# A change to a kernel

A Trainium2 kernel in raw Bass. Each change is traced through the code before it is run; then its result is given, and at the end why.

## The inputs

From the reference program:

~~~python
kernel_name = 'mk_gps_d1_gnn_r32_7830a0'
~~~

The reference program's inputs, by name, type and shape:

~~~text
x: float32 [3125, 256]
src: int32 [53125]
dst: int32 [53125]
edge_type_64: int32 [53125]
L0_gnn_query_emb: float32 [256]
L0_gnn_Wq: float32 [256, 256]
L0_gnn_bq: float32 [256]
L0_gnn_Wk: float32 [256, 256]
L0_gnn_bk: float32 [256]
L0_gnn_Wv: float32 [256, 256]
L0_gnn_bv: float32 [256]
L0_gnn_rel_w: float32 [64, 64]
L0_gnn_Wo: float32 [256, 256]
L0_gnn_bo: float32 [256]
L0_gnn_gamma: float32 [256]
L0_gnn_beta: float32 [256]
L0_mix_Wq: float32 [256, 256]
L0_mix_Wkv: float32 [512, 256]
L0_mix_Wproj: float32 [256, 256]
L0_mix_bproj: float32 [256]
L0_ffn_gate_w: float32 [256, 8]
L0_ffn_gate_b: float32 [8]
L0_ffn_W1: float32 [8, 256, 512]
L0_ffn_b1: float32 [8, 512]
L0_ffn_W2: float32 [8, 512, 256]
L0_ffn_b2: float32 [8, 256]
~~~

## The kernel

This version passes the check below. Parts that the changes do not touch are left out, as marked.

~~~python
from contextlib import ExitStack
# ... lines 2 to 7 stand in the diff
AX = mybir.AxisListType
P = 128
N = 3125
C = 256
NT = (N + P - 1) // P
E_REAL = 53125
ET = (E_REAL + P - 1) // P
H, D = 4, 64
NREL = 64
MD = 32
NS = ET + NT - 1
SC = 4
SP_ = NS // SC
G = 4
NG = NS // G
UN = 10
RG = 5
BIG = 1.0e30
EPS = 1.0e-5
# ... lines 27 to 29 left out
class Seq:
    def __init__(self, eng, sem, base=0, per=None):
        self.eng, self.sem, self.base, self.n, self.per = eng, sem, base, 0, per
    def __call__(self, ins):
        ins.then_inc(self.sem, 1)
        self.n += 1
        self.eng.wait_ge(self.sem, self.base + self.n)
    def close(self):
        assert self.per is None or self.n == self.per, (self.n, self.per)
def wait(eng, sem, count):
# ... lines 40 to 59 stand in the diff
            sp.dma_start(WQM[:, :, :], d["m_WqT"].rearrange("(k p) n -> p k n", p=P)).then_inc(s_ld, 16)
            for j, n in enumerate(("g_bq", "g_bk", "g_bv")):
# ... lines 62 to 77 stand in the diff
            v.memset(T["onesr"][:, :], 1.0).then_inc(s_one, 1)
            v.memset(T["zero"][:, :], 0.0).then_inc(s_one, 1)
            v.wait_ge(s_id, 3)
            q(v.tensor_copy(T["iota_f"][:, :], T["iota_i"][:, :]))
            q(v.tensor_copy(T["iota_p"][:, :], T["iota_pi"][:, :]))
# ... lines 83 to 149 stand in the diff
            pe.wait_ge(s_ld, 160)
# ... lines 151 to 182 stand in the diff
def phase_steps(nc, sem, T, d):
    s_ld, s_v, s_io, s_pe, s_cp, s_g, s_st, s_rdy, s_tr, s_ev = (sem("st_" + n) for n in
        ("loads", "vector", "iota", "products", "copied", "gathered", "stored", "ready", "transposed", "evac"))
    EI, rows, DL = T["EI"], T["rows"], T["DL"]
    with nc.Block() as block:
        @block.sync
        def _(sp):
# ... lines 190 to 197 stand in the diff
            pool.iota(T["t_i"][0:1, :], [[1, ET]], base=0, channel_multiplier=0).then_inc(s_io, 1)
            pool.iota(T["s_i"][:, :], [[SP_, SC]], base=0, channel_multiplier=1).then_inc(s_io, 1)
            pool.wait_ge(s_cp, 1)
            for c in range(SC):
                pool.indirect_dma_start(EI[0:SP_, c, :], None, d["edges"], bass.IndirectOffsetOnAxis(ap=T["tI"][0:SP_, c:c + 1], axis=0)).then_inc(s_g, 16)
        @block.vector
        def _(v):
            q = Seq(v, s_v)
            v.wait_ge(s_ld, 16)
# ... lines 207 to 210 left out
            q(v.tensor_copy(T["st"][0:1, :], T["t_i"][0:1, :]))
            v.tensor_tensor(T["st"][0:1, 1:ET], T["st"][0:1, 1:ET], T["hi"][0:1, 0:ET - 1], ALU.add).then_inc(s_rdy, 1)
            q(v.tensor_copy(T["s_f"][:, :], T["s_i"][:, :]))
            v.wait_ge(s_pe, 1)
            for c in range(SC):
                q(v.tensor_scalar(T["junk"][:, :], T["ps_a"][:, 0:ET], T["s_f"][:, c:c + 1], None, ALU.is_le, ALU.add,
                                  accum_out=T["cnt"][:, c:c + 1]))
            q(v.tensor_scalar(T["cnt"][:, :], T["cnt"][:, :], -1.0, None, ALU.add))
            q(v.tensor_tensor(T["bS"][:, :], T["s_f"][:, :], T["cnt"][:, :], ALU.subtract))
# ... lines 220 to 226 stand in the diff
                q(v.tensor_copy(DL[0:R, c, :], EI[0:R, c, 0:P]))
                q(v.tensor_scalar(DL[0:R, c, :], DL[0:R, c, :], T["b128"][0:R, c:c + 1], -1.0, ALU.subtract, ALU.max))
                q(v.tensor_scalar(DL[0:R, c, :], DL[0:R, c, :], float(P), None, ALU.min))
                q(v.tensor_scalar(T["valid"][0:R, c, :], DL[0:R, c, :], 0.0, None, ALU.is_ge))
                q(v.tensor_scalar(T["junk"][0:R, 0:P], DL[0:R, c, :], float(P), None, ALU.is_lt))
                q(v.tensor_tensor(T["valid"][0:R, c, :], T["valid"][0:R, c, :], T["junk"][0:R, 0:P], ALU.mult))
                for nb, pen in ((1, "penf"), (2, "penb")):
                    q(v.tensor_tensor(T[pen][0:R, c, :], EI[0:R, c, 0:P], EI[0:R, c, nb * P:(nb + 1) * P], ALU.not_equal))
                    q(v.tensor_tensor(T[pen][0:R, c, :], T[pen][0:R, c, :], T["valid"][0:R, c, :], ALU.mult))
# ... lines 236 to 242 stand in the diff
            q(v.tensor_copy(T["DC"][:, :], T["ps_b"][:, 0:NS]))
        @block.tensor
        def _(pe):
            pe.wait_ge(s_rdy, 1)
            pe.matmul(T["ps_a"][:, 0:ET], T["onesr"][0:1, :], T["st"][0:1, :], start=True, stop=True).then_inc(s_pe, 1)
            pe.wait_ge(s_v, 12)
            for c in range(SC):
                m = pe.transpose(T["ps_a"][0:1, c * SP_:(c + 1) * SP_], T["bS"][0:SP_, c:c + 1], T["ident"][0:SP_, 0:SP_])
# ... lines 251 to 264 left out
def feed_indices(a, T, ixs, s_ix, s_used):
    def group(j, u):
        g = UN * j + u
        wait(a, s_used, g - RG + 1)
        a.copy(ixs[:, u % RG, :], T["SRC"][:, bass.ds(g * G, G)]).then_inc(s_ix, 1)
    each_group(a, group)
def gather_rows(pool, table, ixs, rows, s_ix, s_g):
    def group(j, u):
        pool.wait_ge(s_ix, UN * j + u + 1)
        pool.nop(nofuse=True)
        for k in range(G):
            c0 = ((u % RG) * G + k) * C
            pool.indirect_dma_start(rows[:, c0:c0 + C], None, table,
                                    bass.IndirectOffsetOnAxis(ap=ixs[:, u % RG, k:k + 1], axis=0)).then_inc(s_g[u % RG][k], 16)
# ... lines 279 to 281 left out
def phase_scores(nc, sem, T, d):
    s_bc = [sem(f"sc_rows{h}") for h in range(2)]
    s_g = [[sem(f"sc_gathered{h}{k}") for k in range(G)] for h in range(RG)]
    s_ix, s_oh, s_q, s_ku, s_pr, s_done, s_ld, s_rel = (sem("sc_" + n) for n in
        ("indices", "onehots", "products", "modified", "multiplied", "reduced", "loads", "relations"))
    with nc.Block() as block:
        @block.sync
        def _(sp):
            sp.dma_start(T["rel"][:, :], d["g_rel_w"]).then_inc(s_ld, 16)
            def group(j, u):
                g, h = UN * j + u, u % 2
                wait(sp, s_oh, 2 * g - 2)
                sp.dma_start(T["dlb"][:, h, :], d["dl_rows"][bass.ds(g * G, G), :].rearrange("s e -> (s e)").unsqueeze(0).broadcast_to([P, G * P])).then_inc(s_bc[h], 16)
                sp.dma_start(T["tyb"][:, h, :], d["ty_rows"][bass.ds(g * G, G), :].rearrange("s e -> (s e)").unsqueeze(0).broadcast_to([NREL, G * P])).then_inc(s_bc[h], 16)
            each_group(sp, group)
        @block.scalar
        def _(a):
            feed_indices(a, T, T["ixs"], s_ix, s_ku)
        @block.gpsimd
        def _(pool):
# ... lines 302 to 352 stand in the diff
    R, B = SP_, SC * H
    ST, SX, F, penL, LR, E4, CR = (T[n] for n in ("ST", "SX", "F", "penL", "LR", "E4", "CR"))
    S4 = T["S"][:, :].rearrange("p (c s h) -> p c h s", c=SC, h=H)
    def flat(t):
        return t[0:R, :, :].rearrange("p b e -> p (b e)")
    def by_head(pen):
        return pen[0:R, :, :].unsqueeze(2).broadcast_to([R, SC, H, P])
    with nc.Block() as block:
        @block.tensor
        def _(pe):
# ... lines 363 to 366 left out
            for w in range(2):
# ... lines 368 to 371 left out
                m.then_inc(s_e, 1)
# ... lines 373 to 376 left out
            pe.wait_ge(s_x, 1)
# ... lines 378 to 382 left out
        def _(a):
            a.wait_ge(s_in, 1)
            a.activation(ST[0:R, :, :], ST[0:R, :, :], ACT.Exp).then_inc(s_x, 1)
        @block.vector
        def _(v):
# ... lines 388 to 392 left out
            def direction(w, src, out, pen, edge, end, order):
# ... lines 394 to 398 left out
                v.tensor_copy(LR[0:R, 1, :].rearrange("p (c h) -> p c h", h=H),
                              T["rp"][0:R, :].unsqueeze(2).broadcast_to([R, SC, H])).then_inc(s_lr, 1)
                v.wait_ge(s_e, w + 1)
                q(v.tensor_copy(T["E2"][0:H, :, :], T["ps_e"][0:H, :, 0:NS]))
                if w == 0:
                    q(v.tensor_tensor_scan(E4[0:H, :], T["E2"][0:H, 1, :], T["E2"][0:H, 0, :], -BIG, ALU.add, ALU.max))
                    q(v.memset(CR[0:H, 0:1], -BIG))
                    v.tensor_copy(CR[0:H, 1:NS], E4[0:H, 0:NS - 1]).then_inc(s_c, 1)
                else:
                    q(v.tensor_tensor_scan(E4[0:H, ::-1], T["E2"][0:H, 1, ::-1], T["E2"][0:H, 0, ::-1], -BIG, ALU.add, ALU.max))
                    q(v.memset(CR[0:H, NS - 1:NS], -BIG))
                    v.tensor_copy(CR[0:H, 0:NS - 1], E4[0:H, 1:NS]).then_inc(s_c, 1)
# ... lines 411 to 417 left out
            v.tensor_tensor(flat(ST), flat(ST), flat(SX), ALU.subtract).then_inc(s_in, 1)
# ... lines 419 to 421 left out
def phase_aggregate(nc, sem, T, d):
    s_g = [[sem(f"ag_gathered{h}{k}") for k in range(G)] for h in range(RG)]
    s_ix, s_oh, s_w, s_o, s_acc = (sem("ag_" + n) for n in ("indices", "onehots", "weighted", "products", "added"))
    A = C + H
    with nc.Block() as block:
# ... lines 427 to 433 left out
        def _(pe):
            def group(j, u):
                g, h = UN * j + u, u % 2
                pe.wait_ge(s_oh, (g + 1) * G)
                pe.wait_ge(s_w, g + 1)
                wait(pe, s_acc, (g - 1) * G + 1)
                for k in range(G):
# ... lines 441 to 443 left out
                    pe.matmul(o[:, C:A], lhs, T["S"][:, bass.ds((g * G + k) * H, H)], start=True, stop=True).then_inc(s_o, 1)
            each_group(pe, group)
        @block.vector
        def _(v):
            v.memset(T["ACC"][:, :], 0.0).then_inc(s_acc, 1)
            def weigh(j, u):
                g, h = UN * j + u, u % 2
                wait(v, s_o, (g - 1) * G)
                for k in range(G):
                    v.tensor_scalar(T["PM"][:, h, k, :], T["iota_f"][:, :], T["DC"][:, bass.ds(g * G + k, 1)], None, ALU.is_equal).then_inc(s_oh, 1)
                for k in range(G):
                    v.wait_ge(s_g[u % RG][k], landed(j, u))
                v.tensor_tensor(T["WV"][:, h, :].rearrange("p (x d) -> p x d", d=D),
                                T["VG"][:, (u % RG) * G * C:(u % RG + 1) * G * C].rearrange("p (x d) -> p x d", d=D),
# ... lines 458 to 468 stand in the diff
                weigh(0, u)
                add(0, u - 1)
            with v.Fori(1, NG // UN, 1) as j:
                weigh(j, 0)
                add(j - 1, UN - 1)
                for u in range(1, UN):
                    weigh(j, u)
                    add(j, u - 1)
            add(NG // UN - 1, UN - 1)
def phase_combine(nc, sem, T, d):
    s_ld, s_w, s_vt, s_i, s_v, s_c, s_pe, s_ct, s_m, s_a, s_t, s_tc, s_y, s_q, s_sq, s_g, s_xf, s_nd, s_ra, s_gl = (sem("cb_" + n) for n in
        ("loads", "weights", "v_rows", "iota", "vector", "context", "context_turned", "context_copied", "mix_matrix", "scalar",
         "turned", "turned_copied", "rows", "mixed", "variance", "gates", "normed", "denominators", "reciprocals", "logits"))
    A = C + H
    X, rstd, nmr, QT, ACC, Y = (T[n] for n in ("X", "rstd", "nmr", "QT", "ACC", "Y"))
    CH = [(n0, min(512, NT * P - n0)) for n0 in range(0, NT * P, 512)]
    with nc.Block() as block:
        @block.sync
        def _(sp):
            sp.dma_start(T["Wo"][:, :, :], d["g_Wo"].rearrange("(k p) n -> p k n", p=P)).then_inc(s_ld, 16)
            sp.dma_start(T["WP"][:, :, :], d["m_WprojT"].rearrange("(k p) n -> p k n", p=P)).then_inc(s_ld, 16)
            sp.dma_start(T["GW"][:, :, :], d["f_gate_w"].rearrange("(k p) n -> p k n", p=P)).then_inc(s_ld, 16)
            for j, n in enumerate(("g_bo", "m_bproj")):
                sp.dma_start(T["brow2"][0:1, j * C:(j + 1) * C], d[n].rearrange("(a n) -> a n", a=1)).then_inc(s_ld, 16)
            sp.dma_start(T["gbrow"][0:1, :], d["f_gate_b"].rearrange("(a n) -> a n", a=1)).then_inc(s_ld, 16)
            for n in ("gamma", "beta"):
                sp.dma_start(T[n][:, :], d["g_" + n].rearrange("(a n) -> a n", a=1).broadcast_to([P, C])).then_inc(s_ld, 16)
            def rows(i):
                wait(sp, s_vt, i)
                sp.dma_start(T["Vt"][:, :], d["vtab"][bass.ds(i * P, P), :]).then_inc(s_w, 16)
# ... lines 499 to 502 left out
        def _(pool):
            pool.iota(T["bd_o"][:, :], [[0, P]], base=0, channel_multiplier=1).then_inc(s_i, 1)
            pool.iota(T["rank_i"][:, :], [[-1, NEXP]], base=NEXP, channel_multiplier=0).then_inc(s_i, 1)
            pool.iota(T["bd_e"][:, :], [[1, P]], base=0, channel_multiplier=0).then_inc(s_i, 1)
        @block.vector
        def _(v):
# ... lines 509 to 514 left out
            for a in range(2):
                q(v.tensor_scalar(T["KS"][:, a, :], T["BD"][:, :], T["CTX"][:, a, P:P + 1], None, ALU.mult))
                v.tensor_tensor(T["CB"][:, a, :], T["CTX"][:, a, 0:P], T["BD"][:, :], ALU.mult).then_inc(s_c, 1)
# ... lines 518 to 521 left out
            for j, (a, n0, w) in enumerate([(a, n0, w) for a in range(2) for n0, w in CH]):
                v.wait_ge(s_nd, j + 1)
                wait(v, s_ra, j)
                q(v.tensor_scalar(T["dv"][:, 0:w], T["ps_d"][:, j % 2, 0:w], 1e-6, None, ALU.max))
                q(v.reciprocal(T["dv"][:, 0:w], T["dv"][:, 0:w]))
                v.tensor_tensor(QT[:, a, n0:n0 + w], QT[:, a, n0:n0 + w], T["dv"][:, 0:w], ALU.mult).then_inc(s_ra, 1)
            n0 = q.n
# ... lines 529 to 534 left out
            def head(i):
                q = Seq(v, s_v, i * 11 + n0, 11)
                acc = ACC[:, bass.ds(i * A, A)]
# ... lines 538 to 545 left out
                v.tensor_tensor(m3, m3, T["dn"][:, :].unsqueeze(2).broadcast_to([P, H, D]), ALU.mult).then_inc(s_vt, 1)
# ... lines 547 to 552 left out
                v.tensor_tensor(x, x, T["ps_y"][:, C:2 * C], ALU.add).then_inc(s_q, 1)
# ... lines 554 to 558 left out
            def inverse_deviation(k):
                mv = T["mv2"][:, :].rearrange("p (t a) -> p t a", a=2)
                v.tensor_scalar(rstd[:, :], mv[:, :, 1], EPS, None, ALU.add).then_inc(s_sq, 1)
                v.wait_ge(s_a, k)
# ... lines 563 to 582 left out
            def last(i):
                v.wait_ge(s_t, i + NT)
                v.tensor_scalar(T["xn2"][:, :], X[:, bass.ds(i, 1), :].rearrange("p a c -> p (a c)"), rstd[:, bass.ds(i, 1)], nmr[:, bass.ds(i, 1)],
                                ALU.mult, ALU.add).then_inc(s_xf, 1)
# ... lines 587 to 634 left out
        def _(pe):
# ... lines 636 to 648 left out
            def head(i):
                pe.wait_ge(s_vt, i + 1)
                pe.transpose(T["ps_t2"][:, 0, :], T["msg"][:, 0:P], T["ident"][:, :])
                pe.transpose(T["ps_t2"][:, 1, :], T["msg"][:, P:C], T["ident"][:, :]).then_inc(s_t, 1)
                pe.wait_ge(s_tc, 2 * i + 2)
                wait(pe, s_q, i)
# ... lines 655 to 659 left out
                pe.matmul(T["ps_y"][:, C:2 * C], T["onesr"][0:1, :], T["brow2"][0:1, C:2 * C], start=False, stop=True).then_inc(s_y, 1)
# ... lines 661 to 663 left out
            def gates(i):
                pe.wait_ge(s_xf, i + 1)
                pe.transpose(T["ps_t2"][:, 0, :], T["xn2"][:, 0:P], T["ident"][:, :])
                pe.transpose(T["ps_t2"][:, 1, :], T["xn2"][:, P:C], T["ident"][:, :]).then_inc(s_t, 1)
                pe.wait_ge(s_tc, 2 * NT + 2 * i + 2)
                wait(pe, s_g, i)
                for k in range(2):
                    pe.matmul(T["ps_y"][:, 0:NEXP], T["mT"][:, k, :], T["GW"][:, k, :], start=(k == 0), stop=False)
                pe.matmul(T["ps_y"][:, 0:NEXP], T["onesr"][0:1, :], T["gbrow"][0:1, :], start=False, stop=True).then_inc(s_gl, 1)
# ... lines 673 to 676 left out
def phase_experts(nc, sem, T, d):
    s_w = [sem(f"ex_weights{h}") for h in range(2)]
    s_b, s_h, s_hg, s_y, s_acc, s_ct, s_cc, s_o = (sem("ex_" + n) for n in
# ... lines 680 to 683 left out
    X, XF = T["X"], T["XF"]
    with nc.Block() as block:
        @block.sync
        def _(sp):
# ... lines 688 to 695 left out
            for t in range(NT):
                r = min(P, N - t * P)
                sp.dma_start(d["out"][t * P:t * P + r, :], X[0:r, t, :]).then_inc(s_o, 16)
            sp.wait_ge(s_o, 16 * NT)
        @block.tensor
        def _(pe):
            pe.wait_ge(s_b, 16)
            for t in range(NT):
                if t:
                    pe.wait_ge(s_cc, t)
                pe.transpose(T["ps_w"][0:NEXP, 0:P], T["CW"][:, t, :], T["ident"][:, :]).then_inc(s_ct, 1)
# ... lines 707 to 736 left out
        def _(a):
            for t in range(NT):
                a.wait_ge(s_ct, t + 1)
                a.copy(T["cT"][0:NEXP, :], T["ps_w"][0:NEXP, 0:P]).then_inc(s_cc, 1)
            for e in range(NEXP):
                a.wait_ge(s_w[e % 2], 48 * (e // 2 + 1))
                def chunk(j):
                    g = e * NCH + j
                    a.wait_ge(s_y, g * TC + NT)
                    for m in range(HC):
                        a.wait_ge(s_h, g * HC + m + 1)
                        a.activation(T["HT"][:, m, :].rearrange("p (w n) -> p w n", w=2), T["ps_h"][:, m % 2, :, 0:CW_ // 2], ACT.Gelu,
                                     bias=T["b1"][:, e % 2, m:m + 1]).then_inc(s_hg, 1)
# ... lines 750 to 753 left out
        def _(v):
            for t in range(NT):
                v.wait_ge(s_y, t + 1)
                v.tensor_tensor(X[:, t, :], X[:, t, :], T["ps_o2"][:, 0, 0:C], ALU.add).then_inc(s_acc, 1)
            for e in range(NEXP):
                with v.Fori(0, NCH, 1) as j:
                    for t in range(TC):
                        n = (e * NCH + j) * TC + t
                        v.wait_ge(s_y, n + 1 + NT)
                        v.wait_ge(s_acc, n + NT)
                        x = X[:, bass.ds(j * TC + t, 1), :].rearrange("p a c -> p (a c)")
                        v.scalar_tensor_tensor(out=x, in0=T["ps_o2"][:, t % 2, 0:C], scalar=T["CW"][:, bass.ds(j * TC + t, 1), e:e + 1].rearrange("p a b -> p (a b)"),
                                               in1=x, op0=ALU.mult, op1=ALU.add).then_inc(s_acc, 1)
DRAM_IN = ["x", "edges", "g_query", "g_Wq", "g_bq", "g_Wk", "g_bk", "g_Wv", "g_bv", "g_rel_w", "g_Wo", "g_bo", "g_gamma",
           "g_beta", "m_WqT", "m_WkvT", "m_WprojT", "m_bproj", "f_gate_w", "f_gate_b", "f_W1", "f_b1", "f_W2", "f_b2"]
# ... lines 769 to 776 stand in the diff
        T = {}
        def sbuf(stack, spec):
            for n, (shape, dt) in spec.items():
                T[n] = stack.enter_context(nc.sbuf_tensor(n, list(shape), dt))
        def psum(stack, spec):
            for n, (shape, dt) in spec.items():
                T[n] = stack.enter_context(nc.psum_tensor(n, list(shape), dt))
        sbuf(ctx, {"X": ((P, NT, C), F32), "rstd": ((P, NT), F32), "nmr": ((P, NT), F32), "QT": ((P, 2, NT * P), F32),
                   "CTX": ((P, 2, P + 1), F32), "iota_f": ((P, P), F32), "iota_p": ((P, 1), F32), "ident": ((P, P), F32),
# ... lines 786 to 813 stand in the diff
            with ExitStack() as ph:
                sbuf(ph, {"ST": ((P, SC * H, P), F32), "SX": ((P, SC * H, P), F32), "F": ((P, SC * H, P), F32),
                          "penL": ((P, SC * H, P), F32), "LR": ((P, 2, SC * H), F32), "rp": ((P, SC), F32),
                          "E2": ((H, 2, NS), F32), "E4": ((H, NS), F32), "CR": ((H, NS), F32), "inj": ((P, SC * H), F32)})
                psum(ph, {"ps_s": ((P, SC, 512), F32), "ps_e": ((P, 2, 512), F32), "ps_c2": ((P, SC * H), F32)})
                phase_softmax_weights(nc, sem, T, d)
            with ExitStack() as ph:
                sbuf(ph, {"VG": ((P, RG * G * C), F32), "WV": ((P, 2, G * C), F32), "PM": ((P, 2, G, P), F32), "ixv": ((P, RG, G), I32)})
                psum(ph, {"ps_o": ((P, 2 * G, 512), F32)})
                phase_aggregate(nc, sem, T, d)
            if dbg == "S":
                s_o = sem("s_o")
                with nc.Block() as block:
                    @block.sync
                    def _(sp):
                        sp.dma_start(d["out_S"], T["S"][:, :]).then_inc(s_o, 16)
                        sp.dma_start(d["out_A"], T["ACC"][:, :]).then_inc(s_o, 16)
# ... lines 831 to 833 left out
        with ExitStack() as ph:
# ... lines 835 to 843 left out
            phase_combine(nc, sem, T, d)
        with ExitStack() as ph:
# ... lines 846 to 848 left out
            phase_experts(nc, sem, T, d)
# ... lines 850 to 883 left out
~~~

## The check

Each version is built for the chip and then run in the instruction-level simulator with its race detector on. The run must end, and the outputs must be finite and agree with the reference within bounds. A version can fail by a data race, a semaphore race, a deadlock, NaN or inf, wrong values, a read of memory that it has not written, or a refusal by the build. The simulator fills memory that was never written with NaN and refuses most reads of bytes that still belong to an earlier tile.

## Change 1, to the kernel above

~~~diff
--- before.py
+++ after.py
@@ -2,6 +2,7 @@
 import concourse.bass as bass
 from concourse import mybir
 F32 = mybir.dt.float32
+BF16 = mybir.dt.bfloat16
 I32 = mybir.dt.int32
 ALU = mybir.AluOpType
 ACT = mybir.ActivationFunctionType
@@ -40,20 +41,30 @@
     if isinstance(count, int) and count <= 0:
         return
     eng.wait_ge(sem, count)
+def each_tile(eng, body):
+    body(0, 0)
+    with eng.Fori(0, (NT - 1) // 2, 1) as j:
+        body(2 * j + 1, 1)
+        body(2 * j + 2, 0)
+def load_values(nc, engine, ap, high):
+    return nc.values_load_multi_w_load_instructions(ap, engines=(engine,), min_val=0, max_val=high,
+                                                    skip_runtime_bounds_check_because="the step list holds node blocks only")[1]
 def phase_project(nc, sem, T, d):
-    s_ld, s_x, s_v, s_a, s_t, s_tc, s_mm = (sem(n) for n in
-        ("pj_loads", "pj_x", "pj_vector", "pj_scalar", "pj_transposed", "pj_xnT", "pj_products"))
-    s_id, s_one, s_kv, s_ctx, s_e, s_sq, s_xn, s_kvb, s_k, s_mn, s_ev = (sem(n) for n in
-        ("pj_iota", "pj_const", "pj_kv_stored", "pj_context", "pj_exp", "pj_sqrt", "pj_xn", "pj_kv_ready", "pj_k", "pj_min", "pj_evac"))
+    s_ld, s_x, s_id, s_one, s_v, s_sq, s_a, s_p = (sem("pj_" + n) for n in
+        ("loads", "x", "iota", "constants", "vector", "variance", "deviation", "pool"))
+    s_xn, s_t, s_tc, s_mm, s_r, s_e, s_vb, s_k, s_qf, s_q3, s_kvb, s_ctx = (sem("pj_" + n) for n in
+        ("normed", "turned", "turned_copied", "products", "negative_part", "exp", "v_copied", "evacuated", "q_ready", "q_split",
+         "kv_ready", "context"))
+    s_kv = [sem(f"pj_kv_stored{h}") for h in range(2)]
     X, W, WQM, rstd, nmr = T["X"], T["W"], T["WQM"], T["rstd"], T["nmr"]
-    stats, xnb, xnT, kvb, mn, ex, kb, vb = (T[n] for n in ("stats", "xnb", "xnT", "kvb", "mn", "ex", "kb", "vb"))
-    ps_t, ps_n, ps_q, ps_c = T["ps_t"], T["ps_n"], T["ps_q"], T["ps_c"]
-    NLOAD = 8 + 4 + 1
+    xnb, xnT, kvb, ex, kb, vb, qf = (T[n] for n in ("xnb", "xnT", "kvb", "ex", "kb", "vb", "qf"))
+    ps_t, ps_n, ps_c = T["ps_t"], T["ps_n"], T["ps_c"]
+    XQ = 5
     with nc.Block() as block:
         @block.sync
         def _(sp):
-            for t in range(0, NT, 5):
-                sp.dma_start(X[:, t:t + 5, :], d["x"][t * P:(t + 5) * P, :].rearrange("(t p) c -> p t c", p=P)).then_inc(s_x, 16)
+            for t in range(0, NT, NT // XQ):
+                sp.dma_start(X[:, t:t + NT // XQ, :], d["x"][t * P:(t + NT // XQ) * P, :].rearrange("(t p) c -> p t c", p=P)).then_inc(s_x, 16)
             for j, n in enumerate(("g_Wq", "g_Wk", "g_Wv")):
                 sp.dma_start(W[:, :, j * C:(j + 1) * C], d[n].rearrange("(k p) n -> p k n", p=P)).then_inc(s_ld, 16)
             sp.dma_start(W[:, :, 3 * C:5 * C], d["m_WkvT"].rearrange("(k p) n -> p k n", p=P)).then_inc(s_ld, 16)
@@ -62,16 +73,35 @@
                 sp.dma_start(T["brow"][0:1, j * C:(j + 1) * C], d[n].rearrange("(a n) -> a n", a=1)).then_inc(s_ld, 16)
             for k in range(2):
                 sp.dma_start(T["qe"][:, k:k + 1], d["g_query"][k * P:(k + 1) * P].rearrange("(p a) -> p a", a=1)).then_inc(s_ld, 16)
-            with sp.Fori(0, NT, 1) as i:
+            def store(i, h):
                 sp.wait_ge(s_kvb, 2 * i + 2)
-                sp.dma_start(d["ktab"][bass.ds(i * P, P), :], kvb[:, 0:C]).then_inc(s_kv, 16)
-                sp.dma_start(d["vtab"][bass.ds(i * P, P), :], kvb[:, C:2 * C]).then_inc(s_kv, 16)
-            sp.wait_ge(s_kv, 32 * NT)
+                sp.dma_start(d["ktab"][bass.ds(i * P, P), :], kvb[:, h, 0:C]).then_inc(s_kv[h], 16)
+                sp.dma_start(d["vtab"][bass.ds(i * P, P), :], kvb[:, h, C:2 * C]).then_inc(s_kv[h], 16)
+            each_tile(sp, store)
+            for h in range(2):
+                sp.wait_ge(s_kv[h], 32 * ((NT + 1 - h) // 2))
         @block.gpsimd
         def _(pool):
             pool.iota(T["iota_i"][:, :], [[1, P]], base=0, channel_multiplier=0).then_inc(s_id, 1)
             pool.iota(T["iota_pi"][:, :], [[1, 1]], base=0, channel_multiplier=1).then_inc(s_id, 1)
             pool.iota(T["node_i"][:, :], [[P, NT]], base=0, channel_multiplier=1).then_inc(s_id, 1)
+            def split(i, h):
+                q = Seq(pool, s_p, 4 * i, 4)
+                def part(n):
+                    return T["Q3"][:, bass.ds(i * 3 * C + n * C, C)]
+                pool.wait_ge(s_qf, i + 1)
+                pool.nop(nofuse=True)
+                q(pool.tensor_copy(part(0), qf[:, h, :]))
+                pool.nop(nofuse=True)
+                q(pool.tensor_tensor(qf[:, h, :], qf[:, h, :], part(0), ALU.subtract))
+                pool.nop(nofuse=True)
+                q(pool.tensor_copy(part(1), qf[:, h, :]))
+                pool.nop(nofuse=True)
+                q(pool.tensor_tensor(qf[:, h, :], qf[:, h, :], part(1), ALU.subtract))
+                q.close()
+                pool.nop(nofuse=True)
+                pool.tensor_copy(part(2), qf[:, h, :]).then_inc(s_q3, 1)
+            each_tile(pool, split)
         @block.vector
         def _(v):
             q = Seq(v, s_v)
@@ -83,67 +113,94 @@
             q(v.tensor_copy(T["mask"][:, :], T["node_i"][:, :]))
             q(v.tensor_scalar(T["mask"][:, :], T["mask"][:, :], float(N), None, ALU.is_lt))
             v.tensor_scalar(T["ident"][:, :], T["iota_f"][:, :], T["iota_p"][:, 0:1], None, ALU.is_equal).then_inc(s_one, 1)
+            v.wait_ge(s_ld, 16 * 10)
+            q(v.tensor_scalar(T["qe"][:, :], T["qe"][:, :], 0.1, None, ALU.mult))
+            v.wait_ge(s_one, 3)
+            for k in range(2):
+                v.tensor_scalar(T["qbc"][:, k, :], T["onesr"][:, :], T["qe"][:, k:k + 1], None, ALU.mult).then_inc(s_sq, 1)
             for t in range(NT):
-                if t % 5 == 0:
-                    v.wait_ge(s_x, 80)
-                q(v.bn_stats(stats[:, 0:6], X[:, t, :]))
-                q(v.bn_aggr(T["mv"][:, t, :], stats[:, 0:6]))
-            q(v.tensor_scalar(rstd[:, :], T["mv"][:, :, 1], EPS, None, ALU.add))
-            v.engine_nop().then_inc(s_sq, 1)
+                if t == 0:
+                    v.wait_ge(s_x, 16 * XQ)
+                v.bn_stats(T["stats"][:, t, :], X[:, t, :]).then_inc(s_v, 1)
+                q.n += 1
+            for t in range(NT):
+                v.wait_ge(s_v, q.n - NT + t + 1)
+                v.bn_aggr(T["mv"][:, t, :], T["stats"][:, t, :]).then_inc(s_v, 1)
+            q.n += NT
+            v.wait_ge(s_v, q.n)
+            v.tensor_scalar(rstd[:, :], T["mv"][:, :, 1], EPS, None, ALU.add).then_inc(s_sq, 1)
+            v.wait_ge(s_mm, 1)
+            q(v.tensor_copy(T["bias"][:, 0:512], ps_n[:, 0, 0, :]))
+            q(v.tensor_copy(T["bias"][:, 512:768], ps_n[:, 0, 1, 0:256]))
+            q(v.tensor_scalar(T["bias"][:, 0:C], T["bias"][:, 0:C], 0.125, None, ALU.mult))
             v.wait_ge(s_a, 1)
             q(v.reciprocal(rstd[:, :], rstd[:, :]))
             q(v.tensor_tensor(nmr[:, :], T["mv"][:, :, 0], rstd[:, :], ALU.mult))
             q(v.tensor_scalar(nmr[:, :], nmr[:, :], -1.0, None, ALU.mult))
-            v.wait_ge(s_ld, 16 * 10)
-            q(v.tensor_scalar(T["qe"][:, :], T["qe"][:, :], 0.1, None, ALU.mult))
-            v.wait_ge(s_one, 3)
-            for k in range(2):
-                q(v.tensor_scalar(T["qbc"][:, k, :], T["onesr"][:, :], T["qe"][:, k:k + 1], None, ALU.mult))
-            v.engine_nop().then_inc(s_sq, 1)
-            v.wait_ge(s_mm, 1)
-            q(v.tensor_copy(T["bias"][:, 0:512], ps_n[:, 0, :]))
-            q(v.tensor_copy(T["bias"][:, 512:768], ps_n[:, 1, 0:256]))
-            q(v.tensor_scalar(T["bias"][:, 0:C], T["bias"][:, 0:C], 0.125, None, ALU.mult))
-            n0 = q.n
-            v.memset(T["vb"][:, :, :], 0.0).then_inc(s_v, 1)
-            n0 += 1
-            def tile(i):
-                q = Seq(v, s_v, i * 3 + n0, 3)
-                wait(v, s_t, i)
-                v.tensor_scalar(xnb[:, :], X[:, bass.ds(i, 1), :].rearrange("p a c -> p (a c)"), rstd[:, bass.ds(i, 1)],
+            for h in range(2):
+                q(v.tensor_copy(vb[:, h, :, P:P + 1], T["onesr"][:, 0:2].unsqueeze(2)))
+            def normalise(i, h):
+                wait(v, s_t, i - 1)
+                v.tensor_scalar(xnb[:, h, :], X[:, bass.ds(i, 1), :].rearrange("p a c -> p (a c)"), rstd[:, bass.ds(i, 1)],
                                 nmr[:, bass.ds(i, 1)], ALU.mult, ALU.add).then_inc(s_xn, 1)
+            def evacuate(i, h):
                 v.wait_ge(s_mm, i + 2)
-                v.scalar_tensor_tensor(out=T["QN"][:, bass.ds(i * C, C)], in0=ps_n[:, 0, 0:C], scalar=0.125,
-                                       in1=T["bias"][:, 0:C], op0=ALU.mult, op1=ALU.add).then_inc(s_ev, 1)
-                wait(v, s_kv, i * 32)
-                v.tensor_tensor(kvb[:, 0:C], ps_n[:, 0, C:2 * C], T["bias"][:, C:2 * C], ALU.add).then_inc(s_kvb, 1)
-                v.tensor_tensor(kvb[:, C:2 * C], ps_n[:, 1, 0:C], T["bias"][:, 2 * C:3 * C], ALU.add).then_inc(s_kvb, 1)
-                wait(v, s_e, i)
-                v.tensor_scalar(mn[:, 0:C], ps_n[:, 1, C:2 * C], 0.0, None, ALU.min).then_inc(s_mn, 1)
-                v.tensor_scalar(mn[:, C:2 * C], ps_q[:, 0:C], 0.0, None, ALU.min).then_inc(s_mn, 1)
-                wait(v, s_ctx, i)
-                q(v.tensor_copy(vb[:, :, 0:P], ps_n[:, 2, 0:C].rearrange("p (a c) -> p a c", a=2)))
+                wait(v, s_q3, i - 1)
+                v.scalar_tensor_tensor(out=qf[:, h, :], in0=ps_n[:, h, 0, 0:C], scalar=0.125,
+                                       in1=T["bias"][:, 0:C], op0=ALU.mult, op1=ALU.add).then_inc(s_qf, 1)
+                if not isinstance(i, int) or i >= 2:
+                    v.wait_ge(s_kv[h], (i - h) * 16)
+                v.tensor_tensor(kvb[:, h, 0:C], ps_n[:, h, 0, C:2 * C], T["bias"][:, C:2 * C], ALU.add).then_inc(s_kvb, 1)
+                v.tensor_tensor(kvb[:, h, C:2 * C], ps_n[:, h, 1, 0:C], T["bias"][:, 2 * C:3 * C], ALU.add).then_inc(s_kvb, 1)
                 v.wait_ge(s_e, i + 1)
-                q(v.scalar_tensor_tensor(out=kb[:, :], in0=ps_n[:, 1, C:2 * C], scalar=0.0, in1=ex[:, 0:C], op0=ALU.max, op1=ALU.add))
-                q(v.scalar_tensor_tensor(out=T["QT"][:, :, bass.ds(i * P, P)], in0=ps_q[:, 0:C].rearrange("p (a c) -> p a c", a=2),
-                                         scalar=0.0, in1=ex[:, C:2 * C].rearrange("p (a c) -> p a c", a=2), op0=ALU.max, op1=ALU.add))
-                q.close()
-                v.tensor_copy(vb[:, :, P:P + 1], T["mask"][:, bass.ds(i, 1)].unsqueeze(1).broadcast_to([P, 2, 1])).then_inc(s_k, 1)
-            tile(0)
-            with v.Fori(1, NT, 1) as i:
-                tile(i)
+                v.scalar_tensor_tensor(out=T["QT"][:, :, bass.ds(i * P, P)], in0=ps_n[:, h, 2, C:2 * C].rearrange("p (a c) -> p a c", a=2),
+                                       scalar=0.0, in1=ex[:, h, C:2 * C].rearrange("p (a c) -> p a c", a=2), op0=ALU.max, op1=ALU.add).then_inc(s_v, 1)
+                wait(v, s_ctx, i - 1)
+                v.scalar_tensor_tensor(out=kb[:, h, :], in0=ps_n[:, h, 1, C:2 * C], scalar=0.0, in1=ex[:, h, 0:C], op0=ALU.max,
+                                       op1=ALU.add).then_inc(s_v, 1)
+                v.wait_ge(s_v, q.n + 2 * i + 2)
+                v.tensor_scalar(kb[:, h, :], kb[:, h, :], T["mask"][:, bass.ds(i, 1)], None, ALU.mult).then_inc(s_k, 1)
+            normalise(0, 0)
+            normalise(1, 1)
+            evacuate(0, 0)
+            with v.Fori(0, (NT - 3) // 2, 1) as j:
+                normalise(2 * j + 2, 0)
+                evacuate(2 * j + 1, 1)
+                normalise(2 * j + 3, 1)
+                evacuate(2 * j + 2, 0)
+            normalise(NT - 1, 0)
+            evacuate(NT - 2, 1)
+            evacuate(NT - 1, 0)
             v.wait_ge(s_ctx, NT + 1)
-            q = Seq(v, s_v, n0 + 3 * NT)
-            q(v.tensor_copy(T["CTX"][:, :, :], ps_c[:, :, :]))
+            v.tensor_copy(T["CTX"][:, :, :], ps_c[:, :, :]).then_inc(s_v, 1)
         @block.scalar
         def _(a):
-            a.wait_ge(s_sq, 1)
+            a.wait_ge(s_sq, 3)
             a.activation(rstd[:, :], rstd[:, :], ACT.Sqrt).then_inc(s_a, 1)
-            with a.Fori(0, NT, 1) as i:
+            def copy_turned(i, h):
                 a.wait_ge(s_t, i + 1)
-                a.copy(xnT[:, :, :], ps_t[:, :, :]).then_inc(s_tc, 1)
-                a.wait_ge(s_mn, 2 * i + 2)
-                a.activation(ex[:, :], mn[:, :], ACT.Exp).then_inc(s_e, 1)
+                wait(a, s_mm, i)
+                a.copy(xnT[:, h, :, :], ps_t[:, :, :]).then_inc(s_tc, 1)
+            def parts(i, h):
+                a.wait_ge(s_mm, i + 2)
+                wait(a, s_k, i - 1)
+                a.activation(ex[:, h, 0:C], ps_n[:, h, 1, C:2 * C], ACT.Relu, scale=-1.0).then_inc(s_r, 1)
+                a.activation(ex[:, h, C:2 * C], ps_n[:, h, 2, C:2 * C], ACT.Relu, scale=-1.0).then_inc(s_r, 1)
+                wait(a, s_ctx, i - 1)
+                a.copy(vb[:, h, :, 0:P], ps_n[:, h, 2, 0:C].rearrange("p (a c) -> p a c", a=2)).then_inc(s_vb, 1)
+                a.wait_ge(s_r, 2 * i + 2)
+                a.activation(ex[:, h, :], ex[:, h, :], ACT.Exp, scale=-1.0).then_inc(s_e, 1)
+            copy_turned(0, 0)
+            copy_turned(1, 1)
+            parts(0, 0)
+            with a.Fori(0, (NT - 3) // 2, 1) as j:
+                copy_turned(2 * j + 2, 0)
+                parts(2 * j + 1, 1)
+                copy_turned(2 * j + 3, 1)
+                parts(2 * j + 2, 0)
+            copy_turned(NT - 1, 0)
+            parts(NT - 2, 1)
+            parts(NT - 1, 0)
         @block.tensor
         def _(pe):
             pe.wait_ge(s_one, 3)
@@ -151,32 +208,51 @@
             pe.wait_ge(s_sq, 2)
             for b, (c0, c1) in enumerate(((0, 512), (512, 768))):
                 for k in range(2):
-                    pe.matmul(ps_n[:, b, 0:c1 - c0], T["qbc"][:, k, :], W[:, k, c0:c1], start=(k == 0), stop=False)
-                m = pe.matmul(ps_n[:, b, 0:c1 - c0], T["onesr"][0:1, :], T["brow"][0:1, c0:c1], start=False, stop=True)
+                    pe.matmul(ps_n[:, 0, b, 0:c1 - c0], T["qbc"][:, k, :], W[:, k, c0:c1], start=(k == 0), stop=False)
+                m = pe.matmul(ps_n[:, 0, b, 0:c1 - c0], T["onesr"][0:1, :], T["brow"][0:1, c0:c1], start=False, stop=True)
             m.then_inc(s_mm, 1)
             for a in range(2):
                 pe.matmul(ps_c[:, a, :], T["zero"][:, 0:P], T["zero"][:, 0:P + 1], start=True, stop=False, skip_group_check=True)
-            def tile(i):
+            def turn(i, h):
                 pe.wait_ge(s_xn, i + 1)
-                pe.transpose(ps_t[:, 0, :], xnb[:, 0:P], T["ident"][:, :])
-                pe.transpose(ps_t[:, 1, :], xnb[:, P:C], T["ident"][:, :]).then_inc(s_t, 1)
+                wait(pe, s_tc, i)
+                pe.transpose(ps_t[:, 0, :], xnb[:, h, 0:P], T["ident"][:, :])
+                pe.transpose(ps_t[:, 1, :], xnb[:, h, P:C], T["ident"][:, :]).then_inc(s_t, 1)
+            def project(i, h):
                 pe.wait_ge(s_tc, i + 1)
-                wait(pe, s_k, i)
+                wait(pe, s_k, i - 1)
+                wait(pe, s_vb, i - 1)
                 for b, (c0, c1) in enumerate(((0, 512), (512, 1024), (1024, 1280))):
                     for k in range(2):
-                        pe.matmul(ps_n[:, b, 0:c1 - c0], xnT[:, k, :], W[:, k, c0:c1], start=(k == 0), stop=(k == 1))
+                        pe.matmul(ps_n[:, h, b, 0:c1 - c0], xnT[:, h, k, :], W[:, k, c0:c1], start=(k == 0), stop=(k == 1))
                 for o in range(2):
                     for k in range(2):
-                        m = pe.matmul(ps_q[:, o * P:(o + 1) * P], WQM[:, k, o * P:(o + 1) * P], xnT[:, k, :],
-                                      start=(k == 0), stop=(k == 1))
+                        m = pe.matmul(ps_n[:, h, 2, C + o * P:C + (o + 1) * P], WQM[:, k, o * P:(o + 1) * P], xnT[:, h, k, :],
+                                      start=(k == 0), stop=(k == 1), skip_group_check=True)
                 m.then_inc(s_mm, 1)
+            def context(i, h):
                 pe.wait_ge(s_k, i + 1)
+                pe.wait_ge(s_vb, i + 1)
                 for a in range(2):
-                    m = pe.matmul(ps_c[:, a, :], kb[:, a * P:(a + 1) * P], vb[:, a, :], start=False, stop=False, skip_group_check=True)
+                    m = pe.matmul(ps_c[:, a, :], kb[:, h, a * P:(a + 1) * P], vb[:, h, a, :], start=False, stop=False, skip_group_check=True)
                 m.then_inc(s_ctx, 1)
-            tile(0)
-            with pe.Fori(1, NT, 1) as i:
-                tile(i)
+            pe.wait_ge(s_v, 5 + 2 * NT + 3)
+            turn(0, 0)
+            turn(1, 1)
+            project(0, 0)
+            with pe.Fori(0, (NT - 3) // 2, 1) as j:
+                turn(2 * j + 2, 0)
+                project(2 * j + 1, 1)
+                context(2 * j, 0)
+                turn(2 * j + 3, 1)
+                project(2 * j + 2, 0)
+                context(2 * j + 1, 1)
+            turn(NT - 1, 0)
+            project(NT - 2, 1)
+            context(NT - 3, 0)
+            project(NT - 1, 0)
+            context(NT - 2, 1)
+            context(NT - 1, 0)
             for a in range(2):
                 m = pe.matmul(ps_c[:, a, :], T["zero"][:, 0:P], T["zero"][:, 0:P + 1], start=False, stop=True, skip_group_check=True)
             m.then_inc(s_ctx, 1)
@@ -190,8 +266,8 @@
             sp.dma_start(T["last_i"][0:1, :], d["edges"][:, P - 1:P].rearrange("t a -> a t"), allow_slow_non_contiguous=True).then_inc(s_ld, 16)
             sp.wait_ge(s_rdy, 2)
             for c in range(SC):
-                sp.dma_start(d["dl_rows"][c * SP_:(c + 1) * SP_, :], DL[0:SP_, c, :]).then_inc(s_st, 16)
-                sp.dma_start(d["ty_rows"][c * SP_:(c + 1) * SP_, :], rows[0:SP_, c, :]).then_inc(s_st, 16)
+                sp.dma_start(d["dl_rows"][c * SP_:(c + 1) * SP_, :], rows[0:SP_, 0, c, :]).then_inc(s_st, 16)
+                sp.dma_start(d["ty_rows"][c * SP_:(c + 1) * SP_, :], rows[0:SP_, 1, c, :]).then_inc(s_st, 16)
             sp.wait_ge(s_st, 2 * SC * 16)
         @block.gpsimd
         def _(pool):
@@ -220,7 +296,8 @@
             v.tensor_copy(T["tI"][:, :], T["cnt"][:, :]).then_inc(s_cp, 1)
             q(v.tensor_scalar(T["b128"][:, :], T["bS"][:, :], float(P), None, ALU.mult))
             v.wait_ge(s_pe, 2)
-            q(v.tensor_copy(T["bRow"][0:1, :], T["ps_a"][0:1, 0:NS]))
+            q(v.tensor_scalar(T["qRow"][0:1, :], T["ps_a"][0:1, 0:NS], float(3 * C), None, ALU.mult))
+            q(v.tensor_scalar(T["aRow"][0:1, :], T["ps_a"][0:1, 0:NS], float(C + H), None, ALU.mult))
             v.wait_ge(s_g, 16 * SC)
             R = SP_
             for c in range(SC):
@@ -236,7 +313,8 @@
                     q(v.tensor_scalar(T[pen][0:R, c, :], T[pen][0:R, c, :], -BIG, None, ALU.mult))
                 q(v.tensor_scalar(T["valid"][0:R, c, :], T["valid"][0:R, c, :], -1.0, BIG, ALU.add, ALU.mult))
                 q(v.tensor_copy(T["srow"][0:R, c, :], EI[0:R, c, 3 * P:4 * P]))
-                q(v.tensor_copy(rows[0:R, c, :], EI[0:R, c, 4 * P:5 * P]))
+                q(v.tensor_copy(rows[0:R, 1, c, :], EI[0:R, c, 4 * P:5 * P]))
+                q(v.tensor_copy(rows[0:R, 0, c, :], DL[0:R, c, :]))
             v.engine_nop().then_inc(s_rdy, 1)
             v.wait_ge(s_pe, 3)
             q(v.tensor_copy(T["SRC"][:, :], T["ps_a"][:, 0:NS]))
@@ -302,51 +380,78 @@
             gather_rows(pool, d["ktab"], T["ixs"], T["KG"], s_ix, s_g)
         @block.tensor
         def _(pe):
-            pe.wait_ge(s_rel, 1)
+            pe.wait_ge(s_rel, 6)
             def group(j, u):
                 g, h = UN * j + u, u % 2
                 pe.wait_ge(s_oh, 2 * g + 2)
                 wait(pe, s_pr, g - 1)
+                at = load_values(nc, mybir.EngineType.PE, T["qRow"][0:1, bass.ds(g * G, G)], (NT - 1) * 3 * C)
                 for k in range(G):
-                    b = pe.value_load(T["bRow"][0:1, bass.ds(g * G + k, 1)], min_val=0, max_val=NT - 1)
-                    pe.matmul(T["ps_qe"][:, h, k, :], T["PT"][:, h, k * P:(k + 1) * P], T["QN"][:, bass.ds(b * C, C)], start=True, stop=True)
-                    m = pe.matmul(T["ps_u"][:, h, k, :], T["OT"][:, h, k * P:(k + 1) * P], T["rel"][:, :], start=True, stop=True)
+                    for n in range(3):
+                        pe.matmul(T["ps_qe"][:, h, k, :], T["PT"][:, h, k * P:(k + 1) * P], T["Q3"][:, bass.ds(at[k] + n * C, C)],
+                                  start=(n == 0), stop=(n == 2))
+                    for n in range(3):
+                        m = pe.matmul(T["ps_u"][:, h, k, :], T["OT"][:, h, k * P:(k + 1) * P], T["rel3"][:, n, :],
+                                      start=(n == 0), stop=(n == 2))
                 m.then_inc(s_q, 1)
             each_group(pe, group)
         @block.vector
         def _(v):
             v.wait_ge(s_ld, 16)
-            v.tensor_scalar(T["rel"][:, :], T["rel"][:, :], 0.2, None, ALU.mult).then_inc(s_rel, 1)
+            q = Seq(v, s_rel)
+            q(v.tensor_scalar(T["rel"][:, :], T["rel"][:, :], 0.2, None, ALU.mult))
+            q(v.tensor_copy(T["rel3"][:, 0, :], T["rel"][:, :]))
+            q(v.tensor_tensor(T["rel"][:, :], T["rel"][:, :], T["rel3"][:, 0, :], ALU.subtract))
+            q(v.tensor_copy(T["rel3"][:, 1, :], T["rel"][:, :]))
+            q(v.tensor_tensor(T["rel"][:, :], T["rel"][:, :], T["rel3"][:, 1, :], ALU.subtract))
+            q(v.tensor_copy(T["rel3"][:, 2, :], T["rel"][:, :]))
             def onehots(j, u):
                 g, h = UN * j + u, u % 2
                 v.wait_ge(s_bc[h], 32 * (j * (UN // 2) + u // 2 + 1))
                 wait(v, s_q, g - 1)
                 v.tensor_scalar(T["PT"][:, h, :], T["dlb"][:, h, :], T["iota_p"][:, 0:1], None, ALU.is_equal).then_inc(s_oh, 1)
                 v.tensor_scalar(T["OT"][:, h, :], T["tyb"][:, h, :], T["iota_p"][0:NREL, 0:1], None, ALU.is_equal).then_inc(s_oh, 1)
-            def finish(j, u):
+            def modify(j, u):
                 g, h = UN * j + u, u % 2
                 for k in range(G):
                     v.wait_ge(s_g[u % RG][k], landed(j, u))
                 v.wait_ge(s_q, g + 1)
-                wait(v, s_done, g)
+                wait(v, s_done, g - 1)
                 KG = T["KG"][:, (u % RG) * G * C:(u % RG + 1) * G * C]
-                v.tensor_tensor(T["KU"][:, :].rearrange("p (s h d) -> p s h d", s=G, h=H), KG.rearrange("p (s h d) -> p s h d", s=G, h=H),
+                v.tensor_tensor(T["KU"][:, h, :].rearrange("p (s h d) -> p s h d", s=G, h=H), KG.rearrange("p (s h d) -> p s h d", s=G, h=H),
                                 T["ps_u"][:, h, :, :].unsqueeze(2).broadcast_to([P, G, H, D]), ALU.add).then_inc(s_ku, 1)
+            def multiply(j, u):
+                g, h = UN * j + u, u % 2
                 v.wait_ge(s_ku, g + 1)
-                v.tensor_tensor(T["KU"][:, :], T["KU"][:, :], T["ps_qe"][:, h, :, :].rearrange("p s c -> p (s c)"), ALU.mult).then_inc(s_pr, 1)
+                v.tensor_tensor(T["KU"][:, h, :], T["KU"][:, h, :], T["ps_qe"][:, h, :, :].rearrange("p s c -> p (s c)"), ALU.mult).then_inc(s_pr, 1)
+            def reduce(j, u):
+                g, h = UN * j + u, u % 2
                 v.wait_ge(s_pr, g + 1)
-                v.tensor_reduce(T["S"][:, bass.ds(g * G * H, G * H)], T["KU"][:, :].rearrange("p (x d) -> p x d", d=D), AX.X, ALU.add).then_inc(s_done, 1)
+                v.tensor_reduce(T["S"][:, bass.ds(g * G * H, G * H)], T["KU"][:, h, :].rearrange("p (x d) -> p x d", d=D), AX.X, ALU.add).then_inc(s_done, 1)
+            def ahead(j, u):
+                return (j, u - 1) if u else (j - 1, UN - 1)
             onehots(0, 0)
-            for u in range(1, UN):
+            onehots(0, 1)
+            modify(0, 0)
+            for u in range(2, UN):
+                multiply(0, u - 2)
                 onehots(0, u)
-                finish(0, u - 1)
+                modify(0, u - 1)
+                reduce(0, u - 2)
             with v.Fori(1, NG // UN, 1) as j:
-                onehots(j, 0)
-                finish(j - 1, UN - 1)
-                for u in range(1, UN):
+                for u in range(UN):
+                    one = ahead(j, u)
+                    two = ahead(*one)
+                    multiply(*two)
                     onehots(j, u)
-                    finish(j, u - 1)
-            finish(NG // UN - 1, UN - 1)
+                    modify(*one)
+                    reduce(*two)
+            last = NG // UN - 1
+            multiply(last, UN - 2)
+            modify(last, UN - 1)
+            reduce(last, UN - 2)
+            multiply(last, UN - 1)
+            reduce(last, UN - 1)
 def phase_softmax_weights(nc, sem, T, d):
     s_v, s_pe, s_in, s_lr, s_e, s_c, s_x, s_ev = (sem("sm_" + n) for n in
         ("vector", "rows", "ready", "ends", "ends_turned", "carry", "exp", "evac"))
@@ -458,11 +563,11 @@
                                 T["S"][:, bass.ds(g * G * H, G * H)].unsqueeze(2).broadcast_to([P, G * H, D]), ALU.mult).then_inc(s_w, 1)
             def add(j, u):
                 g, h = UN * j + u, u % 2
+                at = load_values(nc, mybir.EngineType.DVE, T["aRow"][0:1, bass.ds(g * G, G)], (NT - 1) * A)
                 for k in range(G):
-                    b = v.value_load(T["bRow"][0:1, bass.ds(g * G + k, 1)], min_val=0, max_val=NT - 1)
                     v.wait_ge(s_o, g * G + k + 1)
                     v.wait_ge(s_acc, g * G + k + 1)
-                    acc = T["ACC"][:, bass.ds(b * A, A)]
+                    acc = T["ACC"][:, bass.ds(at[k], A)]
                     v.tensor_tensor(acc, acc, T["ps_o"][:, h * G + k, 0:A], ALU.add).then_inc(s_acc, 1)
             weigh(0, 0)
             for u in range(1, UN):
@@ -769,8 +874,8 @@
 def build(nc, d, dbg=None):
     d["ktab"] = nc.dram_tensor("ktab", (NT * P, C), F32).ap()
     d["vtab"] = nc.dram_tensor("vtab", (NT * P, C), F32).ap()
-    d["dl_rows"] = nc.dram_tensor("dl_rows", (NS, P), F32).ap()
-    d["ty_rows"] = nc.dram_tensor("ty_rows", (NS, P), F32).ap()
+    d["dl_rows"] = nc.dram_tensor("dl_rows", (NS, P), BF16).ap()
+    d["ty_rows"] = nc.dram_tensor("ty_rows", (NS, P), BF16).ap()
     with ExitStack() as ctx:
         def sem(name):
             return ctx.enter_context(nc.semaphore(name))
@@ -786,28 +891,28 @@
                    "onesr": ((P, P), F32), "zero": ((P, P + 1), F32)})
         sbuf(ctx, {"CW": ((P, NT, NEXP), F32), "ACC": ((P, NT * (C + H)), F32)})
         with ExitStack() as gnn:
-            sbuf(gnn, {"QN": ((P, NT * C), F32)})
+            sbuf(gnn, {"Q3": ((P, NT * 3 * C), BF16)})
             with ExitStack() as ph:
                 sbuf(ph, {"W": ((P, 2, 5 * C), F32), "WQM": ((P, 2, C), F32), "brow": ((1, 3 * C), F32), "qe": ((P, 2), F32),
-                          "qbc": ((P, 2, P), F32), "bias": ((P, 3 * C), F32), "stats": ((P, 6), F32), "mv": ((P, NT, 2), F32),
-                          "xnb": ((P, C), F32), "xnT": ((P, 2, P), F32), "kvb": ((P, 2 * C), F32), "mn": ((P, 2 * C), F32),
-                          "ex": ((P, 2 * C), F32), "kb": ((P, C), F32), "vb": ((P, 2, P + 1), F32), "mask": ((P, NT), F32),
+                          "qbc": ((P, 2, P), F32), "bias": ((P, 3 * C), F32), "stats": ((P, NT, 6), F32), "qf": ((P, 2, C), F32), "mv": ((P, NT, 2), F32),
+                          "xnb": ((P, 2, C), F32), "xnT": ((P, 2, 2, P), F32), "kvb": ((P, 2, 2 * C), F32),
+                          "ex": ((P, 2, 2 * C), F32), "kb": ((P, 2, C), F32), "vb": ((P, 2, 2, P + 1), F32), "mask": ((P, NT), F32),
                           "iota_i": ((P, P), I32), "iota_pi": ((P, 1), I32), "node_i": ((P, NT), I32)})
-                psum(ph, {"ps_n": ((P, 3, 512), F32), "ps_q": ((P, 512), F32), "ps_t": ((P, 2, P), F32), "ps_c": ((P, 2, P + 1), F32)})
+                psum(ph, {"ps_n": ((P, 2, 3, 512), F32), "ps_t": ((P, 2, P), F32), "ps_c": ((P, 2, P + 1), F32)})
                 phase_project(nc, sem, T, d)
-            sbuf(gnn, {"SRC": ((P, NS), I32), "DC": ((P, NS), F32), "bRow": ((1, NS), I32), "penf": ((P, SC, P), F32),
+            sbuf(gnn, {"SRC": ((P, NS), I32), "DC": ((P, NS), F32), "qRow": ((1, NS), I32), "aRow": ((1, NS), I32), "penf": ((P, SC, P), F32),
                        "penb": ((P, SC, P), F32), "valid": ((P, SC, P), F32), "S": ((P, NS * H), F32)})
             with ExitStack() as ph:
                 sbuf(ph, {"last_i": ((1, ET), I32), "t_i": ((1, ET), I32), "hi": ((1, ET), F32), "st": ((1, ET), F32),
                           "s_i": ((P, SC), I32), "s_f": ((P, SC), F32), "junk": ((P, ET), F32), "cnt": ((P, SC), F32),
                           "bS": ((P, SC), F32), "b128": ((P, SC), F32), "tI": ((P, SC), I32), "EI": ((P, SC, 5 * P), I32),
-                          "DL": ((P, SC, P), F32), "rows": ((P, SC, P), F32), "srow": ((P, SC, P), F32)})
+                          "DL": ((P, SC, P), F32), "rows": ((P, 2, SC, P), BF16), "srow": ((P, SC, P), F32)})
                 psum(ph, {"ps_a": ((P, 512), F32), "ps_b": ((P, 512), F32)})
                 phase_steps(nc, sem, T, d)
             with ExitStack() as ph:
-                sbuf(ph, {"dlb": ((P, 2, G * P), F32), "tyb": ((NREL, 2, G * P), F32), "ixs": ((P, RG, G), I32),
-                          "KG": ((P, RG * G * C), F32), "PT": ((P, 2, G * P), F32), "OT": ((NREL, 2, G * P), F32),
-                          "rel": ((NREL, D), F32), "KU": ((P, G * C), F32)})
+                sbuf(ph, {"dlb": ((P, 2, G * P), BF16), "tyb": ((NREL, 2, G * P), BF16), "ixs": ((P, RG, G), I32),
+                          "KG": ((P, RG * G * C), F32), "PT": ((P, 2, G * P), BF16), "OT": ((NREL, 2, G * P), BF16), "rel3": ((NREL, 3, D), BF16),
+                          "rel": ((NREL, D), F32), "KU": ((P, 2, G * C), F32)})
                 psum(ph, {"ps_qe": ((P, 2, G, C), F32), "ps_u": ((P, 2, G, 2 * D), F32)})
                 T["ps_u"] = T["ps_u"][:, :, :, 0:D]
                 phase_scores(nc, sem, T, d)
~~~

### Trace

1. The diff in order.
- BF16 is added, with the helpers `each_tile` and `load_values`.
- Project phase: semaphores are renamed and `s_kv` becomes a pair. xnb, xnT, kvb, ex, kb, vb and qf get two halves. `ps_n` becomes [P,2,3,512] and absorbs ps_q; mn is dropped.
- Pool gains `split`, which writes Q3 in three bf16 parts. Vector is cut into normalise/evacuate, scalar into copy_turned/parts, tensor into turn/project/context.
- Steps: `rows` is [P,2,SC,P] bf16, and bRow becomes qRow and aRow.
- Scores: bf16 one-hots, rel3, doubled KU, and a vector pipeline two groups deep.
- Aggregate: four aRow values are loaded at once.
- Declarations follow these changes.

2. Constants: ET=416, NS=440, SP_=110, NG=110, NG//UN=11, NT=25. Does the memory fit? Persistent buffers are about 81 KB (X 25600, QT 25600, ACC 26000, small ones), and Q3 is 38400. Project adds about 39 KB, giving 159 KB. The later gnn tensors take about 20 KB; scores adds about 38 KB and softmax about 41 KB, near 180 KB. The limit is about 208 KiB. PSUM: ps_n takes 6 banks, ps_t and ps_c one each, 8 in all. Without bank padding, the old ps_c would already have crossed a bank at byte 10240, and its relative position is unchanged.

3. Vector count in project. q covers iota_f, iota_p, mask twice and qe: 5. Then 25 bn_stats and 25 bn_aggr give 55, and three bias operations give 58. The tensor engine waits `5 + 2 * NT + 3` = 58, so both reads of ps_n[:,0,0:2] for the bias finish before project(0,0) overwrites them. Three more for rstd/nmr and two vb columns give q.n=63. Aggregate t waits 5+t+1, which is stats t. s_sq: qbc supplies 1 and 2, rstd supplies 3. Tensor waits 2 and scalar waits 3, and one engine makes all those increments in order.

4. Loop coverage. `Fori(0, 11)` on vector gives normalise 2..23 and evacuate 1..22; the ends add 24 and 23, 24. Tensor: turn 0..24, project 0..24, context 0..21, then 22, 23, 24 with halves 0, 1, 0. Scalar matches. each_tile runs 0, then 1..24. No tile is missed and parity agrees.

5. Buffer reuse.
- xnb[h]: normalise(i) waits s_t >= i-1, so turn(i-2) is done.
- ps_t: turn(i) waits s_tc >= i.
- xnT[h]: copy_turned(i) waits s_mm >= i. The bias product gave one, so project(i-2) is done.
- ps_n[h]: project(i) waits s_k and s_vb >= i-1. The last vector read of tile i-2 precedes its s_k, and scalar's two Relu reads precede the vb copy on a FIFO engine.
- ex[h]: parts waits s_k >= i-1, after both vector readers.
- vb[h] and kb[h]: each waits s_ctx >= i-1, so context(i-2) is done. The constant column P is disjoint from the copy into 0:P.

6. Is kvb safe with the split s_kv? Tile 2 waits (2-0)*16=32, both stores of tile 0. Tile 1 in the loop waits 0. Tile 23 waits 352, which is eleven odd tiles at 32; tile 24 waits 384, twelve even tiles. Stores of tile i are issued only after its s_kvb, so no later increment can stand in. The final waits are 13*32 and 12*32, which match.

7. Mask step: `v.wait_ge(s_v, q.n + 2 * i + 2)`. Each tile adds the QT and kb increments, so tile 0 needs 65 and tile 24 needs 113, both exact. The kb rows are masked and the vb column is one, so the key sum equals the old mask column product. exp(-relu(-x)) is exp(min(x,0)), so the ELU form is kept.

8. Pool split. qf[h] rewriting waits s_q3 >= i-1, so split(i-2) is done. Inside, four Seq operations match `4 * i, 4`, and each dependent reader waits. The last copy raises s_q3. All operands are SBUF; the fp32 minus bf16 result goes to fp32. Three parts retain about 24 bits. Block i starts at 768*i, and qRow is multiplied by 3*C = 768.

9. Deadlock in project? turn(2) needs normalise(2), after evacuate(0), which needs s_mm 2 and s_e 1. Those need project(0) and parts(0), which need only turn(0), turn(1) and their copies. In the middle, turn(3) needs normalise(3) after evacuate(1), after parts(1), after copy_turned(2) and project(1). project(1), and the turn(2) that copy_turned(2) needs, sit before turn(3) on tensor, and the chain always points backwards.

10. Accumulation. In ps_n[h,2], columns 0:256 finish before the query groups start. A start clears bits but not data, by the Trainium skill's PSUM page, so sequential groups in one bank keep their sums. The scores products likewise run n=0..2 to the end before the next group of that bank. ps_c still starts with zero products, and its first context may overwrite those zeros harmlessly.

11. Bank sharing between engines. Scalar reads `ps_n[:, h, 1, C:2 * C]` with Relu while vector may read `ps_n[:, h, 1, 0:C]` for kvb; no semaphore orders them. The skill's PSUM page says that even two reads collide on a shared bank and quadrant. Timing: both leave s_mm >= i+2, scalar's Relu comes first, and vector performs two bank-0 reads before reaching bank 1. copy_turned(i+1) normally finishes during project(i), so overlap is unlikely. No bytes are written, so this is not an ordinary data race. Bank 2 vector reads follow s_e, after scalar's reads. This remains the open risk.

12. Steps phase. rows[.,0] receives DL after its clamps, values -1..128, and rows[.,1] receives types; bf16 holds them exactly. DRAM is bf16 too, so the sync DMA does not cast. `pe.wait_ge(s_v, 12)` lies before the added operations. Tensor waits in lines 251 to 264 are left out. qRow is at most 18432, and 18432+512+256 = 19200 is exactly Q3's width; aRow is at most 6240, plus 260 = 6500, ACC's width.

13. Scores. Six s_rel operations meet the wait of 6. PT/Q3 and OT/rel3 are each bf16 pairs. Vector: onehots 0, 1, modify 0; u=2: multiply 0, onehots 2, modify 1, reduce 0. Group 2 on tensor needs s_pr >= 1, met by multiply 0, before modify 2 asks s_q 3. KU[h] is rewritten after s_done >= g-1. At j=1, u=0 the triple is multiply 8, modify 9, reduce 8; the end handles 108 and 109. Gather reuse still follows s_ku, after the KG read. Each vector operation has at most one PSUM input.

14. The register loader's builder limits are not visible; four live values per group is modest. No certain fault was found. The riskiest new access is project(i) overwriting ps_n[h], closed by `wait(pe, s_k, i - 1)` and `wait(pe, s_vb, i - 1)`. The remaining doubt is the read-read bank overlap of step 11 and the unseen tensor waits. The forecast is a pass.

Verdict before the run: it passes the check (chance of passing: 77 in 100).

### Result

The version failed with a data race.

~~~text
PsumBankConflict: PSUM bank conflict (core 0): Activation READ(ps_n) and the earlier DVE READ(ps_n) both use PSUM bank 1, partitions 0-31, and nothing orders them: the earlier instruction is DVE instruction #74 and engine Activation is only synchronized with DVE instructions through #71.
Prior Instruction I-357 : DVE TensorTensor out=[dt.float32@kvb_set+256:[[1024, 128], [1, 256]]] in=[dt.float32@ps_n_set+512:[[3072, 128], [1, 256]], dt.float32@bias_set+512:[[768, 128], [1, 256]]] op=AluOpType.add  update:S[pj_kv_ready]++1
Current Instruction I-500 : ACT Activation wait:S[pj_products]>=2 out=[dt.float32@ex_set:[[1024, 128], [1, 256]]] in=[dt.float32@ps_n_set+768:[[3072, 128], [1, 256]], 0, -1, 0] func=ActivationFunctionType.Relu  update:S[pj_negative_part]++1
  F
~~~

## Trying a fix

Step 11 found this: DVE instruction #74 (I-357) is the second kvb add, Activation I-500 is the bank-1 Relu, and Activation is synchronized only through DVE #71. A repair must order the two reads; waiting for s_r at 2 * i + 1 leaves the bank-2 scalar work free.

~~~diff
--- before.py
+++ after.py
@@ -152,4 +152,5 @@
                     v.wait_ge(s_kv[h], (i - h) * 16)
                 v.tensor_tensor(kvb[:, h, 0:C], ps_n[:, h, 0, C:2 * C], T["bias"][:, C:2 * C], ALU.add).then_inc(s_kvb, 1)
+                v.wait_ge(s_r, 2 * i + 1)
                 v.tensor_tensor(kvb[:, h, C:2 * C], ps_n[:, h, 1, 0:C], T["bias"][:, 2 * C:3 * C], ALU.add).then_inc(s_kvb, 1)
                 v.wait_ge(s_e, i + 1)
~~~

Scalar raises s_r twice per tile, the bank-1 Relu first, so 2 * i + 1 means that read is complete. Later vector reads of banks 1 and 2 already follow s_e. No cycle appears: that Relu needs only s_mm and evacuate(i-2). The remaining risk is a fault later in the run that this one hid, such as in the register loads or the left-out tensor waits of the steps phase. Chance of passing: 80 in 100.

The patched version passed the check.

The run confirms that vector's second `kvb` add now follows scalar's bank 1 Relu; the patched version was not run on a chip. The patch cures the fault: the add can now run neither before nor beside that Relu, and the rest of the change stands. The forecast's "that Relu needs only s_mm and evacuate(i-2)" is false: for every tile but the last, `copy_turned(i+1)` precedes it on scalar and needs normalise(i+1), which still closes no cycle, since vector issues that before evacuate(i).

## Why change 1 failed

The deciding rule is on the Trainium skill's PSUM page: two engines on one bank and quadrant at once collide, read against read included, even in disjoint columns. On a chip, reads that overlap raise error 1004 and mostly return wrong data. Before the change no such pair arose here: only vector read `ps_n`, and scalar took its Exp input from `mn` in SBUF.

The trace in hindsight. Step 11 found the exact pair and wrote "no semaphore orders them", then discounted it: "overlap is unlikely. No bytes are written, so this is not an ordinary data race". The detector asks for an ordering, not a likely overlap. The timing guess "scalar's Relu comes first" does not fit the message either, which names the vector read as the earlier instruction. Comparing the wait on `s_mm` in both functions with the place of `v.wait_ge(s_e, i + 1)` settled it before the run.

The same step's "Bank 2 vector reads follow s_e, after scalar's reads" holds, but for the vb copy it rests on scalar's queue order: Exp waits for `s_r`, which counts the two Relus and not that copy. The check accepted this in the patched version.

Step 14 then called the finding a remaining doubt, and named as riskiest the `ps_n` overwrite, which is closed.

To carry over. When a change gives a second engine its own accesses to a PSUM tile, list every pair of accesses by two engines, read against read included, by bank and quadrant. Require an ordering through semaphores between them, direct or by way of other instructions, even for disjoint columns; an unordered pair is a failure, not a timing doubt. Check that the count waited for covers every access of the other engine to that bank and quadrant that has to come first.
